# A change to a kernel

A Trainium2 kernel in raw Bass. Each change is traced through the code before it is run; then its result is given, and at the end why.

## The inputs

The reference program's inputs, by name, type and shape:

~~~text
L0_attn_x: float32 [8, 512, 128]
L0_attn_Wq: float32 [128, 128]
L0_attn_bq: float32 [128]
L0_attn_Wk: float32 [128, 128]
L0_attn_bk: float32 [128]
L0_attn_Wv: float32 [128, 128]
L0_attn_bv: float32 [128]
L0_attn_temperature: float32 [16, 1, 1]
L0_ffn_wqkv: float32 [2, 128, 1536]
L0_ffn_q_scale: float32 [2, 64]
L0_ffn_k_scale: float32 [2, 64]
L0_ffn_wo: float32 [2, 512, 128]
L0_ffn_ln_g: float32 [2, 128]
L0_ffn_ln_b: float32 [2, 128]
L0_ffn_w1: float32 [2, 128, 682]
L0_ffn_b1: float32 [2, 682]
L0_ffn_w2: float32 [2, 341, 128]
L0_ffn_b2: float32 [2, 128]
L0_c: float32 [8, 128]
L0_wmod: float32 [128, 768]
~~~

## The kernel

This version passes the check below. Parts that the changes do not touch are left out, as marked.

~~~python
from contextlib import ExitStack
import numpy as np
import concourse.bass as bass
from concourse import mybir
F32 = mybir.dt.float32
F32R = mybir.dt.float32r
BF16 = mybir.dt.bfloat16
ALU = mybir.AluOpType
ACT = mybir.ActivationFunctionType
AX = mybir.AxisListType
P = 128
B, T, D = 8, 512, 128
J = T // P
HA, DA = 16, 8
HQ = 4
L = 2
H, DH, W = 8, 64, 64
INNER = H * DH
PAIRS = H // 2
NW = T // W
HID = (D * 4 * 2) // 3
CH = [P, P, HID - 2 * P]
# ... lines 23 to 25 left out
MASKED = -3.0e38
# ... lines 27 to 33 stand in the diff
AT_UNITS = [(p, g) for p in range(PAIRS) for g in range(2)]
NU = len(AT_UNITS)
# ... lines 36 to 66 stand in the diff
    names = list(UNITS_AFTER)
    if place not in UNITS_AFTER:
# ... lines 69 to 76 left out
GROUPS = [(hh, j) for hh in range(HQ) for j in range(J)]
# ... lines 78 to 83 stand in the diff
def build(nc, x, wmod, wqkv1, wqkv, wo, w1, w2, cols_in, rows_in_, rotary, out):
    with ExitStack() as ctx:
        def sb(name, shape, dt=F32):
            return ctx.enter_context(nc.sbuf_tensor(name, shape, dt))
        def sem(name):
            return ctx.enter_context(nc.semaphore(name))
# ... lines 90 to 96 left out
        bq_col, temp_col = cols[:, 0:1], cols[:, 1:2]
# ... lines 98 to 100 left out
        c_col = cols[:, N_COLS - B:N_COLS]
        rows = sb("rows", [P, 2 * D + 2 * L * DH])
        bk_bc, bv_bc = rows[:, 0:D], rows[:, D:2 * D]
        scale_bc = rows[:, 2 * D:].rearrange("p (w l d) -> p l w d", w=2, l=L)
# ... lines 105 to 114 stand in the diff
        var1, logs1, rstd1, tmp1 = (sb(n, [P, J]) for n in ("var1", "logs1", "rstd1", "tmp1"))
        var_e, logs, rstd0, tmp4 = (sb(n, [P, J]) for n in ("var_e", "logs", "rstd0", "tmp4"))
        qT = sb("qT", [D, J, P])
        hi, lo = sb("hi", [P, 2, J, D], F32R), sb("lo", [P, 2, J, D], F32R)
        k_rows = sb("k_rows", [P, HQ, HQ, T], F32R)
# ... lines 120 to 134 stand in the diff
        sq, sinp = rot_work[:, 0:2], rot_work[:, 2:4]
# ... lines 136 to 146 stand in the diff
        q_bd = sb("q_bd", [P, PAIRS, NW, 2, W])
# ... lines 148 to 150 left out
        gated = prT[:, 0]
        wmod_sb = work[:, 0:6 * D]
        banks = [ctx.enter_context(nc.psum_tensor(f"bank{n}", [P, 512], F32)) for n in range(8)]
        O_BANK = banks[3]
        k_scr = nc.dram_tensor("k_scr", (HQ, HQ, 4, DA, T), F32)
        v_scr = nc.dram_tensor("v_scr", (HQ, HQ, 4, DA, T), F32)
        s_c, s_w, s_rot = sem("s_c"), sem("s_w"), sem("s_rot")
# ... lines 158 to 163 stand in the diff
        a_free = [sem(f"a_free{n}") for n in range(A_BANKS)]
        a_chain = sem("a_chain")
        ln_chain, split_chain = sem("ln_chain"), sem("split_chain")
# ... lines 167 to 173 left out
        av_done = sem("av_done")
# ... lines 175 to 182 left out
        hs_low, hs_up = sem("hs_low"), sem("hs_up")
# ... lines 184 to 201 left out
        def passed(eng, s, n):
            eng.wait_ge(s, n + 1)
        def a_take(pe, b, step):
            k, n = a_at(step)
            passed(pe, a_free[k], b * A_PER + n)
            return banks[k], a_full[k]
        def a_see(eng, b, step):
            k, n = a_at(step)
            eng.wait_ge(a_full[k], b * A_PER + n + 1)
            return banks[k], a_free[k]
        def a_done(eng, b, step):
            k, n = a_at(step)
            passed(eng, a_free[k], b * A_PER + n + 1)
        def b_take(pe, b, step, *read):
            k, n = b_at(step)
            need = {k: n}
            for other in read:
                kk, m = b_at(other)
                need[kk] = max(need.get(kk, 0), m + 1)
            for kk, m in need.items():
                passed(pe, b_free[kk], b * B_PER + m)
            return banks[4 + k], b_full[k]
        def b_see(eng, b, step):
            k, n = b_at(step)
            eng.wait_ge(b_full[k], b * B_PER + n + 1)
            return banks[4 + k], b_free[k]
        def b_done(eng, b, *steps):
            need = {}
            for step in steps:
                k, n = b_at(step)
                need[k] = max(need.get(k, 0), n + 1)
            for k, n in need.items():
                passed(eng, b_free[k], b * B_PER + n)
        def stand(eng):
            eng.wait_ge(s_setup, 1)
        def y_done(eng, b, l, half):
            if half:
                b_done(eng, b, ("wo", l))
# ... lines 240 to 255 stand in the diff
            load(w2_sb[:], w2)
            for l in range(L):
# ... lines 258 to 265 stand in the diff
                    for t, part in enumerate(parts):
                        sp.dma_start(scr[:, :, t].rearrange("q h d s -> (q h) d s"),
                                     part[:, n].rearrange("p j f -> p (j f)").bitcast(F32)).then_inc(parts_out, 16)
                passed(sp, parts_out, b * 16 * 8 + 16 * 8)
                for hh in range(HQ):
                    sp.dma_start(k_rows[32 * hh:32 * hh + 32, hh].bitcast(F32),
# ... lines 272 to 278 stand in the diff
                sp.wait_ge(out_ready, b + 1)
                sp.dma_start(out[b].rearrange("(p j) f -> p j f", j=J), gated).then_inc(stored, 16)
            def batch(b, prep=None):
# ... lines 282 to 286 left out
                    b_shift_v(b, l)
# ... lines 288 to 294 stand in the diff
            a_parts(1)
            with sp.Fori(0, B - 2) as b:
# ... lines 297 to 301 left out
        def _(pool):
            pool.memset(ident[:], 0.0).then_inc(s_zero, 1)
            pool.wait_ge(s_zero, 1)
            pool.affine_select(out=ident[:], in_=ident[:], compare_op=ALU.not_equal, fill=1.0, base=0,
                               pattern=[[-1, P]], channel_multiplier=1).then_inc(s_ident, 1)
            pool.wait_ge(s_ident, 1)
            pool.tensor_copy(ident_h[:], ident[:]).then_inc(s_ident, 1)
# ... lines 309 to 321 stand in the diff
                pool.tensor_tensor(qk[:, i, w, :], qk[:, i, w, :], sinp[:, n % 2, :], ALU.add).then_inc(rot_sum, 1)
# ... lines 323 to 332 left out
                        b_probs(b, l, u)
# ... lines 334 to 353 stand in the diff
                               bias=bq_col).then_inc(free, 1)
# ... lines 355 to 362 left out
            def b_rsqrt(b, l):
                act.wait_ge(b_var, b * L + l + 1)
                act.activation(logs2[:], var2[:], ACT.Ln).then_inc(b_log, 1)
                act.wait_ge(b_log, b * L + l + 1)
                act.activation(rstd02[:], logs2[:], ACT.Exp, scale=-0.5).then_inc(b_rstd, 1)
            def b_enter_rsqrt(b):
                act.wait_ge(x2_var, b + 1)
                act.activation(logs1[:], var1[:], ACT.Ln).then_inc(x2_log, 1)
# ... lines 371 to 386 stand in the diff
                passed(act, ss_ready, (b * L + l) * 2 * J + max(n - 1, 0))
# ... lines 388 to 401 left out
            def b_values(b, l, i):
                bank, free = b_see(act, b, ("v", l, i))
                act.activation(v_al[:, i, :], bank[:], ACT.Copy).then_inc(free, 1)
# ... lines 405 to 413 left out
            def b_probsT(b, l, u):
# ... lines 415 to 419 left out
                act.activation(prT[:, u % 2], bank[:].rearrange("p (w n) -> p w n", w=4), ACT.Copy).then_inc(free, 1)
            def b_ln(b, l):
                bank, free = b_see(act, b, ("lnT", l))
# ... lines 423 to 451 stand in the diff
                        if u < NU:
                            b_exp(b, l, u)
                        a_units(nxt, "scores", l, u)
                        if u >= PT_LAG:
# ... lines 456 to 486 stand in the diff
            batch(B - 1)
        @block.vector
        def _(dve):
# ... lines 490 to 506 left out
            for s in credited:
# ... lines 508 to 550 stand in the diff
                link(last)
                dve.tensor_copy(var, ident[:, 0:J])
                for j in range(J):
                    last = dve.bn_aggr(mv[:, j, :], stats[:, j, :])
                link(last)
                dve.tensor_scalar(var, mv[:, :, 1], LN_EPS, None, ALU.add).then_inc(ready, 1)
# ... lines 557 to 560 left out
            def normalize(dst, src, mv, rstd):
                for j in range(J):
                    last = dve.tensor_scalar(dst[:, j, :], src[:, j, :], mv[:, j, 0:1], rstd[:, j:j + 1],
                                             ALU.subtract, ALU.mult)
# ... lines 565 to 571 stand in the diff
                dve.wait_ge(a_rstd, b + 1)
                newton(var_e[:], rstd0[:], tmp4[:], ln_link)
                normalize(xn, x_sb[:, b % X_SLOTS], mv, rstd0).then_inc(xn_ready, 1)
                ln_end()
# ... lines 576 to 594 left out
                dve.tensor_reduce(neg_max[:, n:n + 1], bank[:], AX.X, ALU.max, negate=True).then_inc(max_ready, 1)
# ... lines 596 to 607 stand in the diff
                dve.tensor_tensor(xn, O_BANK[:].rearrange("p (j f) -> p j f", j=J),
                                  gate_bc[:, 0, b, :].unsqueeze(1).broadcast_to([P, J, D]),
                                  ALU.mult).then_inc(o_read, 1)
# ... lines 611 to 614 left out
            def b_enter_var(b):
                enter_start(b)
                stand(dve)
                dve.wait_ge(x2_ready, b + 1)
                var_of(x_sb[:, b % X_SLOTS], stats1, mv1, var1[:], enter_link, x2_var)
            def b_enter_normalize(b):
                dve.wait_ge(x2_rstd, b + 1)
                newton(var1[:], rstd1[:], tmp1[:], enter_link)
                normalize(xn2, x_sb[:, b % X_SLOTS], mv1, rstd1).then_inc(xn2_ready, 1)
# ... lines 624 to 630 stand in the diff
                dve.wait_ge(sq_ready, k + 1)
                bank, free = b_see(dve, b, ("qk"[w], l, i))
# ... lines 633 to 642 left out
            def b_norm(b, l):
# ... lines 644 to 647 left out
                for i in range(J):
                    passed(dve, rot_sum, (b * L + l) * 2 * J + 2 * i + 2)
                    v = qk[:, i].rearrange("p w (h d) -> p (w h) d", h=H)
                    dve.tensor_tensor(v, v, rn[:, i].rearrange("p w h -> p (w h)").unsqueeze(2)
                                      .broadcast_to([P, 2 * H, DH]), ALU.mult).then_inc(qk_ready, 1)
            def b_heads(b, l, i):
                bank, free = b_see(dve, b, ("qT", l, i))
                dve.wait_ge(q_low, (b * L + l) * J + i + 1)
# ... lines 656 to 662 stand in the diff
                dve.tensor_reduce(neg2[:, u, :], bank[:].rearrange("p (w n) -> p w n", w=4), AX.X, ALU.max,
# ... lines 664 to 667 left out
            def b_heads_out(b, l, u):
# ... lines 669 to 673 left out
                dve.tensor_copy(dst[W:P], src[W:P, :, 1, :]).then_inc(free, 1)
# ... lines 675 to 681 stand in the diff
# ... lines 682 to 685 left out
            def b_ln(b, l):
# ... lines 687 to 690 left out
                normalize(hn, src, mv2, rstd02).then_inc(free, 1)
            def b_up(b, l, k):
# ... lines 693 to 710 stand in the diff
# ... lines 711 to 716 left out
            def a_units(b, *place):
                for n in units_after(*place) if b is not None else ():
                    a_unit(b, n)
            def a_finish(b):
# ... lines 721 to 740 stand in the diff
# ... lines 741 to 748 left out
                        if l == L - 1 and u == NU and nxt is not None:
# ... lines 750 to 786 stand in the diff
            batch(B - 1)
        @block.tensor
# ... lines 789 to 816 stand in the diff
                    bank, full = a_take(pe, b, step)
                    for j in range(J):
                        last = pe.matmul(bank[:, D * j:D * (j + 1)], hT[:, j, :], w, start=True, stop=True)
                    last.then_inc(full, 1)
# ... lines 821 to 827 left out
            def a_values(b, g):
                hh, j = GROUPS[g]
                pe.wait_ge(qz_ready, b * len(GROUPS) + g + 1)
# ... lines 831 to 846 stand in the diff
            def b_project(b, l, i, w):
                bank, full = b_take(pe, b, ("qkv"[w], l, i))
                pe.matmul(bank[:], hs[:, P * i:P * (i + 1)], wqkv_sb[:, l, INNER * w:INNER * (w + 1)],
                          start=True, stop=True).then_inc(full, 1)
            def b_heads(b, l, i):
                pe.wait_ge(qk_ready, (b * L + l) * J + i + 1)
                for w in range(2):
# ... lines 854 to 856 left out
                    last.then_inc(full, 1)
            def b_scores(b, l, u):
# ... lines 859 to 865 stand in the diff
                    last = pe.matmul(bank[:, 2 * W * w:2 * W * (w + 1)], q_bd[:, p, n].rearrange("p h t -> p (h t)"),
                                     kT[:, p, W * n:W * n + 2 * W], start=False, stop=(w == 3))
                last.then_inc(full, 1)
            def b_probsT(b, l, u):
# ... lines 870 to 873 left out
                last.then_inc(full, 1)
            def b_values(b, l, u):
                p, g = AT_UNITS[u]
# ... lines 877 to 884 stand in the diff
                    last = pe.matmul(bank[:, P * w:P * (w + 1)], v[:, P * p:P * (p + 1)], prT[:, u % 2, w, :],
                                     start=True, stop=True)
                last.then_inc(full, 1)
# ... lines 888 to 892 left out
            def b_ln_in(b, l):
                hs_wait(b, l, 1)
                bank, full = b_take(pe, b, ("tok", l))
                for i in range(J):
                    last = pe.transpose(bank[:, P * i:P * (i + 1)], hs[:, P * i:P * (i + 1)], ident[:])
                last.then_inc(full, 1)
# ... lines 899 to 907 left out
            def b_down(b, l):
                bank, full = b_take(pe, b, ("w2", l), *(("up", l, k) for k in range(3)))
                for k in range(3):
                    last = pe.matmul(bank[:], w2_sb[0:CH[k], l, k, :], up[k][0:CH[k]], start=(k == 0), stop=(k == 2))
# ... lines 912 to 922 stand in the diff
                if n >= HQ - 1 + LAG and (n - (HQ - 1 + LAG)) % HQ == 0:
                    a_values(b, (n - (HQ - 1 + LAG)) // HQ)
            def a_units(b, *place):
                for n in units_after(*place) if b is not None else ():
                    if n == 0:
                        a_begin(b)
                    a_unit(b, n)
# ... lines 930 to 932 left out
            def a_finish(b):
# ... lines 934 to 953 stand in the diff
                        a_units(nxt, "scores", l, u)
# ... lines 955 to 959 left out
                        if l == L - 1 and u == NU and nxt is not None:
# ... lines 961 to 985 stand in the diff
# ... lines 986 to 1001 left out
    w2 = np.zeros((L, 3 * P, D), np.float32)
# ... lines 1003 to 1015 left out
    half = np.arange(0, DH, 2, dtype=np.float32)
# ... lines 1017 to 1020 left out
    base = (half + np.float32(0.4 * DH)) / np.float32(1.4 * DH)
    power = (t - T // 2) / np.float32(W // 2)
    scale = base[None, :].astype(np.float32) ** power[:, None]
    scale = np.concatenate([scale, scale], -1).astype(np.float64)
    sign = np.where(np.arange(DH) < DH // 2, -1.0, 1.0)
# ... lines 1026 to 1030 left out
def kernel(**inputs):
# ... lines 1032 to 1035 left out
    for name, a in laid_out(inputs).items():
        a = np.ascontiguousarray(a)
        arrays[f"in_{name}"] = a
        args.append(nc.dram_tensor(f"in_{name}", a.shape, mybir.dt.from_np(a.dtype), kind="ExternalInput").ap())
# ... lines 1040 to 1043 left out
~~~

## The check

Each version is built for the chip and then run in the instruction-level simulator with its race detector on. The run must end, and the outputs must be finite and agree with the reference within bounds. A version can fail by a data race, a semaphore race, a deadlock, NaN or inf, wrong values, a read of memory that it has not written, or a refusal by the build. The simulator fills memory that was never written with NaN and refuses most reads of bytes that still belong to an earlier tile.

## Change 1, to the kernel above

~~~diff
--- before.py
+++ after.py
@@ -27,7 +27,7 @@
 EXP_LN = "natural_log_exp_and_others"
 A_BANKS = 3
 A_UNITS = [(hh, j, q) for hh in range(HQ) for j in range(J) for q in range(HQ)]
-A_ORDER = [("xT", 0), ("xT", 1), "qT", "k", "v"] + A_UNITS
+A_ORDER = ["xT", "qT", "k", "v"] + A_UNITS + ["x2T"]
 A_USE = {s: i for i, s in enumerate(A_ORDER)}
 A_PER = len(A_ORDER) // A_BANKS
 B_BANKS = 4
@@ -36,31 +36,30 @@
 PT_LAG, AV_LAG = 2, 3
 PR_SLOTS = 3
 def b_order():
-    out = [("x2T", 0), ("x2T", 1)]
+    out = []
     for l in range(L):
         for i in range(J):
-            out += [("q", l, i), ("k", l, i)]
+            out += [("q", l, i), ("k", l, i), ("v", l, i)]
         for i in range(J):
             out += [("qT", l, i), ("kT", l, i)]
-        out += [("v", l, i) for i in range(J)]
         for n in range(NU + AV_LAG):
             for name, lag in (("sim", 0), ("pT", PT_LAG), ("av", AV_LAG)):
                 if 0 <= n - lag < NU:
                     out.append((name, l, n - lag))
         out += [("wo", l), ("tok", l), ("lnT", l)]
-        for c in range(3):
-            out += [("gate", l, c), ("up", l, c)]
-        out.append(("w2", l))
-    return out + [("yT", 0), ("yT", 1)]
-UNITS_AFTER = {("enter",): 3}
+        out += [(name, l, c) for name in ("gate", "up") for c in range(3)] + [("w2", l)]
+    return out + [("yT", j) for j in range(J)]
+UNITS_AFTER = {}
 for _l in range(L):
+    if _l:
+        UNITS_AFTER.update({("rotate", _l, n): 1 for n in (3, 7)})
     UNITS_AFTER["norm", _l] = 4
-    UNITS_AFTER.update({("heads", _l, i): 1 for i in range(J)})
-    UNITS_AFTER.update({("v", _l, i): 1 for i in range(J)})
+    UNITS_AFTER.update({("heads", _l, i): 2 for i in range(J)})
     UNITS_AFTER.update({(s, _l, n): 1 for n in range(7 + _l) for s in ("scores", "values")})
-    UNITS_AFTER["wo", _l] = 0 if _l else 2
-    UNITS_AFTER["ln", _l] = 0 if _l else 3
-    UNITS_AFTER["down", _l] = 0 if _l else 2
+    if _l == 0:
+        UNITS_AFTER["wo", _l] = 2
+        UNITS_AFTER["ln", _l] = 3
+        UNITS_AFTER["up", _l] = 3
 LEAD = 1
 LAG = 3
 def units_after(*place):
@@ -78,6 +77,7 @@
 E_RING = 3
 X_SLOTS = 3
 N_W = 6
+QZ_SLOTS = 2
 N_COLS = 2 + 3 * L + 6 * L + B
 LN_CHAIN = 2 + 3
 B_CHAIN = (LN_CHAIN + 3) * L
@@ -105,10 +105,10 @@
         rot = sb("rot", [P, L, J, 2, 2, DH])
         gate_bc = sb("gate_bc", [P, 2, B, D])
         mod_col = sb("mod_col", [D, B, 4])
-        cT = sb("cT", [D, 3, B])
+        cT = sb("cT", [D, 2, B])
         ident = sb("ident", [P, P])
         ident_h = sb("ident_h", [P, P], BF16)
-        mask = sb("mask", [P, 8 * 2 * W], BF16)
+        mask = sb("mask", [P, 5 * 2 * W], BF16)
         x_sb = sb("x_sb", [P, X_SLOTS, J, D])
         stats, mv = sb("stats", [P, J, 6]), sb("mv", [P, J, 2])
         stats1, mv1 = sb("stats1", [P, J, 6]), sb("mv1", [P, J, 2])
@@ -120,15 +120,16 @@
         v_rows = sb("v_rows", [P, HQ, T], F32R)
         neg_max = sb("neg_max", [P, len(A_UNITS)])
         z = sb("z", [P, len(A_UNITS)])
-        rz = sb("rz", [P, len(A_UNITS)])
+        rz = sb("rz", [P, 2 * HQ])
         E = sb("E", [P, E_RING, HQ, T])
         kf = E[:, 0, 0:2, :].rearrange("p n (j f) -> p n j f", j=J)
         hT = E[:, 0, 2, :].rearrange("p (j n) -> p j n", j=J)
         xn = E[:, 0, 3, :].rearrange("p (j f) -> p j f", j=J)
-        qz = sb("qz", [P, HQ, J, HQ, 32])
+        qz = sb("qz", [P, HQ, QZ_SLOTS, HQ, 32])
         stats2, mv2 = sb("stats2", [P, J, 6]), sb("mv2", [P, J, 2])
         var2, logs2, rstd02, tmp2 = (sb(n, [P, J]) for n in ("var2", "logs2", "rstd02", "tmp2"))
         y = sb("y", [D, T])
+        y_in = sb("y_in", [D, T])
         hs = sb("hs", [D, T])
         rot_work = sb("rot_work", [P, 4, INNER])
         xn2 = rot_work[:, 0].rearrange("p (j f) -> p j f", j=J)
@@ -136,11 +137,11 @@
         pr = rot_work[:, 0:PR_SLOTS].rearrange("p s (w n) -> p s w n", w=4)
         work = sb("work", [P, 2 * J * INNER])
         qk = work[:, :].rearrange("p (i w n) -> p i w n", i=J, w=2)
-        v_al = work[:, 0:J * INNER].rearrange("p (i n) -> p i n", i=J)
+        v_al = sb("v_al", [P, J, INNER])
         v_sh = work[:, J * INNER:].rearrange("p (i n) -> p i n", i=J)
         hn = work[:, 0:T].rearrange("p (i n) -> p i n", i=J)
         h2T = work[:, T:2 * T]
-        gel = [work[:, (2 + n) * T:(3 + n) * T] for n in range(2)]
+        gel = [work[:, n * T:(n + 1) * T] for n in (2, 3, 0)]
         up = [work[:, (4 + n) * T:(5 + n) * T] for n in range(3)]
         ss, rn, nt, nlog = (sb(n, [P, J, 2, H]) for n in ("ss", "rn", "nt", "nlog"))
         kT = sb("kT", [P, PAIRS, W + T])
@@ -158,6 +159,7 @@
         s_zero, s_ident, s_mask = sem("s_zero"), sem("s_ident"), sem("s_mask")
         s_mask_done, s_mask_both = sem("s_mask_done"), sem("s_mask_both")
         s_silexp, s_sil, s_mod, s_setup = sem("s_silexp"), sem("s_sil"), sem("s_mod"), sem("s_setup")
+        s_gates = sem("s_gates")
         s_chain = sem("s_chain")
         x_loaded = sem("x_loaded")
         a_full = [sem(f"a_full{n}") for n in range(A_BANKS)]
@@ -240,16 +242,21 @@
             elif l:
                 b_done(eng, b, ("w2", l - 1))
             else:
-                b_done(eng, b, ("x2T", 0), ("x2T", 1))
+                a_done(eng, b, "x2T")
+        def y_of(l, half):
+            return y if l or half else y_in
         block = ctx.enter_context(nc.Block())
         @block.sync
         def _(sp):
             def load(dst, src, s=s_w):
                 sp.dma_start(dst, src).then_inc(s, 16)
+            def a_load(b):
+                sp.dma_start(x_sb[:, b % X_SLOTS], x[b].rearrange("(p j) f -> p j f", j=J)).then_inc(x_loaded, 16)
             load(cols[:], cols_in, s_c)
             load(wmod_sb, wmod, s_c)
+            a_load(0)
+            load(rows[:], rows_in_.partition_broadcast(P))
             load(wqkv1_sb[:], wqkv1)
-            load(rows[:], rows_in_.partition_broadcast(P))
             load(wqkv_sb[:], wqkv)
             load(wo_sb[:], wo)
             load(w1_sb[:], w1)
@@ -258,8 +265,6 @@
                 load(rot[:, l], rotary, s_rot)
             sp.wait_ge(s_mask_done, 1)
             load(mask[W:P], mask[0:W], s_mask_both)
-            def a_load(b):
-                sp.dma_start(x_sb[:, b % X_SLOTS], x[b].rearrange("(p j) f -> p j f", j=J)).then_inc(x_loaded, 16)
             def a_parts(b):
                 for n, (scr, parts) in enumerate(((k_scr, (hi, hi, lo, lo)), (v_scr, (hi, lo, hi, lo)))):
                     sp.wait_ge(parts_ready, b * 2 + n + 1)
@@ -272,7 +277,7 @@
                                  k_scr[:, hh].rearrange("q t d s -> (t d) q s")).then_inc(rows_in, 16)
                 sp.dma_start(v_rows[:].bitcast(F32), v_scr[:].rearrange("q h t d s -> (h t d) q s")).then_inc(rows_in, 16)
             def b_shift_v(b, l):
-                b_done(sp, b, ("v", l, J - 1))
+                b_done(sp, b, ("kT", l, J - 1))
                 sp.dma_start(v_sh[W:P, :, :], v_al[0:W, :, :]).then_inc(v_shifted, 16)
                 sp.dma_start(v_sh[0:W, 1:J, :], v_al[W:P, 0:J - 1, :]).then_inc(v_shifted, 16)
             def b_store(b):
@@ -288,7 +293,6 @@
                 if prep is not None:
                     a_parts(prep)
                 b_store(b)
-            a_load(0)
             sp.wait_ge(x_loaded, 16)
             a_load(1)
             a_parts(0)
@@ -309,13 +313,14 @@
             pool.memset(mask[0:W], 0.0).then_inc(s_mask, 1)
             pool.wait_ge(s_mask, 1)
             pool.affine_select(out=mask[0:W], in_=mask[0:W], compare_op=ALU.is_ge, fill=MASKED, base=0,
-                               pattern=[[0, 8], [1, 2 * W]], channel_multiplier=-1).then_inc(s_mask, 1)
+                               pattern=[[0, 5], [1, 2 * W]], channel_multiplier=-1).then_inc(s_mask, 1)
             pool.wait_ge(s_mask, 2)
             pool.affine_select(out=mask[0:W], in_=mask[0:W], compare_op=ALU.is_ge, fill=MASKED, base=W,
-                               pattern=[[0, 8], [-1, 2 * W]], channel_multiplier=1).then_inc(s_mask, 1)
+                               pattern=[[0, 5], [-1, 2 * W]], channel_multiplier=1).then_inc(s_mask, 1)
             pool.wait_ge(s_mask, 3)
             pool.memset(mask[0:W, 0:W], MASKED).then_inc(s_mask_done, 1)
             pool.memset(k_rows[:].bitcast(F32), 0.0).then_inc(s_zero, 1)
+            pool.memset(q_bd[:], 0.0).then_inc(s_zero, 1)
             def b_rotary(b, l, n):
                 i, w = divmod(n, 2)
                 b_done(pool, b, ("qk"[w], l, i))
@@ -334,20 +339,17 @@
         @block.scalar
         def _(act):
             act.wait_ge(s_c, 32)
-            act.activation(cT[:, 1, :], c_col, ACT.Exp, scale=-1.0).then_inc(s_silexp, 1)
-            act.wait_ge(s_setup, 1)
-            act.wait_ge(s_w, 16 * N_W)
+            act.activation(cT[:, 0, :], c_col, ACT.Exp, scale=-1.0).then_inc(s_silexp, 1)
             def a_rsqrt(b):
                 act.wait_ge(a_var, b + 1)
                 act.activation(logs[:], var_e[:], ACT.Ln).then_inc(a_log, 1)
                 act.wait_ge(a_log, b + 1)
                 act.activation(rstd0[:], logs[:], ACT.Exp, scale=-0.5).then_inc(a_rstd, 1)
             def a_modulate(b):
-                for n in range(2):
-                    stand(act)
-                    bank, free = a_see(act, b, ("xT", n))
-                    act.activation(hT[:, 2 * n:2 * n + 2], bank[:, 0:2 * P].rearrange("p (j n) -> p j n", j=2),
-                                   ACT.Identity, scale=mod_col[:, b, 0:1], bias=mod_col[:, b, 1:2]).then_inc(free, 1)
+                stand(act)
+                bank, free = a_see(act, b, "xT")
+                act.activation(hT, bank[:].rearrange("p (j n) -> p j n", j=J), ACT.Identity,
+                               scale=mod_col[:, b, 0:1], bias=mod_col[:, b, 1:2]).then_inc(free, 1)
             def a_queries(b):
                 bank, free = a_see(act, b, "qT")
                 act.activation(qT[:], bank[:].rearrange("p (j n) -> p j n", j=J), ACT.Identity,
@@ -371,16 +373,14 @@
                 act.wait_ge(x2_log, b + 1)
                 act.activation(rstd1[:], logs1[:], ACT.Exp, scale=-0.5).then_inc(x2_rstd, 1)
             def b_enter(b):
-                y_rows = y[:].rearrange("f (p j) -> f j p", j=J)
-                for n in range(2):
-                    stand(act)
-                    bank, free = b_see(act, b, ("x2T", n))
-                    act.activation(y_rows[:, 2 * n:2 * n + 2], bank[:, 0:2 * P].rearrange("p (j n) -> p j n", j=2),
-                                   ACT.Identity, scale=mod_col[:, b, 2:3],
-                                   bias=mod_col[:, b, 3:4]).then_inc(free, 1)
+                y_rows = y_in[:].rearrange("f (p j) -> f j p", j=J)
+                stand(act)
+                bank, free = a_see(act, b, "x2T")
+                act.activation(y_rows, bank[:].rearrange("p (j n) -> p j n", j=J), ACT.Identity,
+                               scale=mod_col[:, b, 2:3], bias=mod_col[:, b, 3:4]).then_inc(free, 1)
             def b_shift(b, l, half):
                 y_done(act, b, l, half)
-                act.activation(hs[0:W, :], y[0:W, :], ACT.Copy).then_inc(hs_low, 1)
+                act.activation(hs[0:W, :], y_of(l, half)[0:W, :], ACT.Copy).then_inc(hs_low, 1)
             def b_square(b, l, n):
                 i, w = divmod(n, 2)
                 bank, _ = b_see(act, b, ("qk"[w], l, i))
@@ -423,29 +423,26 @@
                 act.activation(h2T, bank[:], ACT.Identity, scale=lng_col[l], bias=lnb_col[l]).then_inc(free, 1)
             def b_gelu(b, l, k):
                 bank, free = b_see(act, b, ("gate", l, k))
-                if k == 2:
-                    b_done(act, b, ("up", l, 0))
-                act.activation(gel[k % 2][0:CH[k]], bank[0:CH[k]], ACT.Gelu,
+                act.activation(gel[k][0:CH[k]], bank[0:CH[k]], ACT.Gelu,
                                bias=b1_col[l][1][k]).then_inc(free, 1)
             def a_units(b, *place):
                 for n in units_after(*place) if b is not None else ():
                     a_exp(b, n)
             def batch(b, nxt=None, prep=None):
                 act.preload_act_table_set(EXP_LN)
-                b_enter(b)
-                a_units(nxt, "enter")
                 for l in range(L):
-                    b_shift(b, l, 0)
+                    if l:
+                        b_shift(b, l, 0)
                     for n in range(2 * J):
                         b_square(b, l, n)
+                        if n % 2:
+                            b_values(b, l, n // 2)
+                        a_units(nxt, "rotate", l, n)
                     a_units(nxt, "norm", l)
                     b_norm(b, l)
                     for i in range(J):
                         b_heads(b, l, i)
                         a_units(nxt, "heads", l, i)
-                    for i in range(J):
-                        b_values(b, l, i)
-                        a_units(nxt, "v", l, i)
                     if l == L - 1 and prep is not None:
                         a_rsqrt(prep)
                     for u in range(NU + PT_LAG):
@@ -456,31 +453,39 @@
                             b_probsT(b, l, u - PT_LAG)
                         a_units(nxt, "values", l, u)
                     a_units(nxt, "wo", l)
+                    if l == L - 1 and nxt is not None:
+                        b_enter_rsqrt(nxt)
                     b_shift(b, l, 1)
+                    if l == L - 1 and nxt is not None:
+                        b_enter(nxt)
+                    b_rsqrt(b, l)
+                    a_units(nxt, "ln", l)
                     if l == L - 1 and prep is not None:
                         a_modulate(prep)
-                    if l == L - 1 and nxt is not None:
-                        b_enter_rsqrt(nxt)
-                    b_rsqrt(b, l)
-                    if l == L - 1 and prep is not None:
-                        a_queries(prep)
-                    a_units(nxt, "ln", l)
                     b_ln(b, l)
                     for k in range(3):
                         b_gelu(b, l, k)
                     if l < L - 1:
                         act.preload_act_table_set(EXP_LN)
-                    a_units(nxt, "down", l)
+                    a_units(nxt, "up", l)
+                if prep is not None:
+                    a_queries(prep)
+                if nxt is not None:
+                    b_shift(nxt, 0, 0)
             act.preload_act_table_set(EXP_LN)
             a_rsqrt(0)
+            act.wait_ge(s_setup, 1)
+            act.wait_ge(s_w, 16 * N_W)
             a_modulate(0)
             a_queries(0)
             for n in range(len(A_UNITS)):
                 a_exp(0, n)
             a_rsqrt(1)
+            b_enter_rsqrt(0)
+            b_enter(0)
             a_modulate(1)
             a_queries(1)
-            b_enter_rsqrt(0)
+            b_shift(0, 0, 0)
             with act.Fori(0, B - 2) as b:
                 batch(b, b + 1, b + 2)
             batch(B - 2, B - 1)
@@ -508,43 +513,48 @@
                 dve.sem_inc(s, 1)
             s_start(0)
             s_link(dve.memset(qz[:], 0.0))
-            s_link(dve.memset(q_bd[:], 0.0))
             s_link(dve.memset(kT[:, :, 0:W], 0.0))
             s_link(dve.memset(hs[W:P, 0:1], 0.0))
-            dve.wait_ge(s_silexp, 1)
-            s_link(dve.tensor_scalar(cT[:, 1, :], cT[:, 1, :], 1.0, None, ALU.add))
-            s_link(dve.reciprocal(cT[:, 2, :], cT[:, 1, :]))
-            dve.tensor_tensor(cT[:, 1, :], c_col, cT[:, 2, :], ALU.mult).then_inc(s_sil, 1)
-            dve.wait_ge(s_mod, 1)
-            m = banks[0][:, 0:4 * B].rearrange("p (m b) -> p m b", m=4)
-            s_link(dve.tensor_scalar(mod_col[:, :, 0], m[:, 0], 1.0, None, ALU.add))
-            s_link(dve.tensor_copy(mod_col[:, :, 1], m[:, 1]))
-            s_link(dve.tensor_scalar(mod_col[:, :, 2], m[:, 2], 1.0, None, ALU.add))
-            s_link(dve.tensor_copy(mod_col[:, :, 3], m[:, 3]))
-            for n in range(4):
-                s_link(dve.tensor_copy(gate_bc[:, :, 2 * n:2 * n + 2, :],
-                                       banks[1 + n][:].rearrange("p (b g f) -> p g b f", b=2, g=2)))
-            raw = gate_bc[:].rearrange("p g b f -> p (g b f)")
-            sign, size = (E[:, n].rearrange("p q s -> p (q s)") for n in range(2))
-            s_link(dve.tensor_scalar(sign, raw, 0.0, 2.0, ALU.is_ge, ALU.mult))
-            s_link(dve.scalar_tensor_tensor(size, raw, -1.0, raw, ALU.mult, ALU.max))
-            s_link(dve.tensor_scalar(size, size, 0.25, None, ALU.max))
-            s_link(dve.scalar_tensor_tensor(raw, sign, -1.0, size, ALU.add, ALU.mult))
-            dve.wait_ge(s_rot, 16 * L)
-            dve.wait_ge(s_w, 16 * N_W)
-            for l in range(L):
-                for w in range(2):
-                    sc = scale_bc[:, l, w, :]
-                    s_link(dve.tensor_tensor(rot[:, l, :, w, 0, :], rot[:, l, :, w, 0, :],
-                                             sc.unsqueeze(1).broadcast_to([P, J, DH]), ALU.mult))
-                    for a in range(2):
-                        r = rot[:, l, :, w, 1, 32 * a:32 * a + 32]
-                        s_link(dve.tensor_tensor(r, r, sc[:, 32 - 32 * a:64 - 32 * a].unsqueeze(1)
-                                                 .broadcast_to([P, J, 32]), ALU.mult))
-            dve.wait_ge(s_zero, 2)
-            dve.wait_ge(s_mask_both, 16)
-            dve.tensor_scalar(bk_bc, bk_bc, temp_col, None, ALU.mult).then_inc(s_setup, 1)
-            dve.wait_ge(s_setup, 1)
+            def silu():
+                dve.wait_ge(s_silexp, 1)
+                s_link(dve.tensor_scalar(cT[:, 0, :], cT[:, 0, :], 1.0, None, ALU.add))
+                s_link(dve.reciprocal(cT[:, 1, :], cT[:, 0, :]))
+                dve.tensor_tensor(cT[:, 0, :], c_col, cT[:, 1, :], ALU.mult).then_inc(s_sil, 1)
+            def modulation():
+                dve.wait_ge(s_mod, 1)
+                m = banks[0][:, 0:4 * B].rearrange("p (m b) -> p m b", m=4)
+                s_link(dve.tensor_scalar(mod_col[:, :, 0], m[:, 0], 1.0, None, ALU.add))
+                s_link(dve.tensor_copy(mod_col[:, :, 1], m[:, 1]))
+                s_link(dve.tensor_scalar(mod_col[:, :, 2], m[:, 2], 1.0, None, ALU.add))
+                s_link(dve.tensor_copy(mod_col[:, :, 3], m[:, 3]))
+                dve.wait_ge(s_zero, 3)
+                dve.wait_ge(s_mask_both, 16)
+                dve.wait_ge(s_w, 16 * N_W)
+                dve.tensor_scalar(bk_bc, bk_bc, temp_col, None, ALU.mult).then_inc(s_setup, 1)
+                dve.wait_ge(s_setup, 1)
+            def gates():
+                dve.wait_ge(s_gates, 1)
+                for n in range(4):
+                    s_link(dve.tensor_copy(gate_bc[:, :, 2 * n:2 * n + 2, :],
+                                           banks[4 + n][:].rearrange("p (b g f) -> p g b f", b=2, g=2)))
+                raw = gate_bc[:].rearrange("p g b f -> p (g b f)")
+                sign = rot_work[:].rearrange("p n f -> p (n f)")
+                size = work[:, J * INNER:]
+                s_link(dve.tensor_scalar(sign, raw, 0.0, 2.0, ALU.is_ge, ALU.mult))
+                s_link(dve.scalar_tensor_tensor(size, raw, -1.0, raw, ALU.mult, ALU.max))
+                s_link(dve.tensor_scalar(size, size, 0.25, None, ALU.max))
+                s_link(dve.scalar_tensor_tensor(raw, sign, -1.0, size, ALU.add, ALU.mult))
+            def tables():
+                dve.wait_ge(s_rot, 16 * L)
+                for l in range(L):
+                    for w in range(2):
+                        sc = scale_bc[:, l, w, :]
+                        s_link(dve.tensor_tensor(rot[:, l, :, w, 0, :], rot[:, l, :, w, 0, :],
+                                                 sc.unsqueeze(1).broadcast_to([P, J, DH]), ALU.mult))
+                        for a in range(2):
+                            r = rot[:, l, :, w, 1, 32 * a:32 * a + 32]
+                            s_link(dve.tensor_tensor(r, r, sc[:, 32 - 32 * a:64 - 32 * a].unsqueeze(1)
+                                                     .broadcast_to([P, J, 32]), ALU.mult))
             def var_of(src, stats, mv, var, link, ready):
                 for j in range(J):
                     last = dve.bn_stats(stats[:, j, :], src[:, j, :])
@@ -565,7 +575,8 @@
                 return last
             def a_var_of(b):
                 ln_start(b)
-                stand(dve)
+                if not isinstance(b, int):
+                    stand(dve)
                 dve.wait_ge(x_loaded, 16 * b + 16)
                 var_of(x_sb[:, b % X_SLOTS], stats, mv, var_e[:], ln_link, a_var)
             def a_normalize(b):
@@ -596,12 +607,14 @@
             def a_weigh(b, g):
                 hh, j = GROUPS[g]
                 a_done(dve, b, A_UNITS[HQ * g + HQ - 1])
-                a_link(dve.reciprocal(rz[:, HQ * g:HQ * g + HQ], z[:, HQ * g:HQ * g + HQ]))
+                a_link(dve.reciprocal(rz[:, HQ * (g % 2):HQ * (g % 2) + HQ], z[:, HQ * g:HQ * g + HQ]))
                 if g == 0:
                     a_done(dve, b, "qT")
-                dve.tensor_tensor(qz[:, hh, j, :, DA * hh:DA * hh + DA],
+                if j >= QZ_SLOTS:
+                    passed(dve, av_done, b * len(GROUPS) + g - QZ_SLOTS + 1)
+                dve.tensor_tensor(qz[:, hh, j % QZ_SLOTS, :, DA * hh:DA * hh + DA],
                                   qT[:, j, :].rearrange("p (q h d) -> p q h d", q=HQ, h=HQ)[:, :, hh, :],
-                                  rz[:, HQ * g:HQ * g + HQ].unsqueeze(2).broadcast_to([P, HQ, DA]),
+                                  rz[:, HQ * (g % 2):HQ * (g % 2) + HQ].unsqueeze(2).broadcast_to([P, HQ, DA]),
                                   ALU.mult).then_inc(qz_ready, 1)
             def a_residual(b):
                 passed(dve, av_done, b * len(GROUPS) + len(GROUPS))
@@ -624,7 +637,7 @@
                 enter_end()
             def b_shift(b, l, half):
                 y_done(dve, b, l, half)
-                dve.tensor_copy(hs[W:P, 1:T], y[W:P, 0:T - 1]).then_inc(hs_up, 1)
+                dve.tensor_copy(hs[W:P, 1:T], y_of(l, half)[W:P, 0:T - 1]).then_inc(hs_up, 1)
             def b_rotate(b, l, n):
                 i, w = divmod(n, 2)
                 k = (b * L + l) * 2 * J + n
@@ -656,7 +669,7 @@
                 dve.tensor_copy(q_bd[W:P, :, 2 * i:2 * i + 2, 1, :],
                                 bank[:].rearrange("p (c w t) -> p c w t", c=PAIRS, w=2)[W:P]).then_inc(free, 1)
             def b_pad_v(b, l):
-                b_see(dve, b, ("v", l, 0))
+                b_see(dve, b, ("kT", l, J - 1))
                 dve.memset(v_sh[0:W, 0, :], 0.0).then_inc(v_pad, 1)
             def b_max(b, l, u):
                 bank, _ = b_see(dve, b, ("sim", l, u))
@@ -675,7 +688,7 @@
             def b_residual(b, l):
                 bank, free = b_see(dve, b, ("wo", l))
                 y_read(dve, b, l, 0)
-                dve.tensor_tensor(y[:], bank[:], y[:], ALU.add).then_inc(free, 1)
+                dve.tensor_tensor(y[:], bank[:], y_of(l, 0)[:], ALU.add).then_inc(free, 1)
             def y_read(dve, b, l, half):
                 dve.wait_ge(hs_low, (b * L + l) * 2 + half + 1)
                 dve.wait_ge(hs_up, (b * L + l) * 2 + half + 1)
@@ -693,18 +706,16 @@
                 bank, free = b_see(dve, b, ("up", l, k))
                 b_done(dve, b, ("gate", l, k))
                 dve.scalar_tensor_tensor(up[k][0:CH[k]], bank[0:CH[k]], b1_col[l][0][k],
-                                         gel[k % 2][0:CH[k]], ALU.add, ALU.mult).then_inc(free, 1)
+                                         gel[k][0:CH[k]], ALU.add, ALU.mult).then_inc(free, 1)
             def b_down(b, l):
                 bank, free = b_see(dve, b, ("w2", l))
                 y_read(dve, b, l, 1)
                 dve.scalar_tensor_tensor(y[:], bank[:], b2_col[l], y[:], ALU.add, ALU.add).then_inc(free, 1)
             def b_out(b):
-                for n in range(2):
-                    bank, free = b_see(dve, b, ("yT", n))
-                    dve.tensor_tensor(gated[:, 2 * n:2 * n + 2], bank[:, 0:2 * P].rearrange("p (j f) -> p j f", j=2),
-                                      gate_bc[:, 1, b, :].unsqueeze(1).broadcast_to([P, 2, D]),
-                                      ALU.mult).then_inc(free, 1)
-                b_done(dve, b, ("yT", 0), ("yT", 1))
+                for j in range(J):
+                    bank, free = b_see(dve, b, ("yT", j))
+                    dve.tensor_tensor(gated[:, j], bank[:, 0:P], gate_bc[:, 1, b, :], ALU.mult).then_inc(free, 1)
+                b_done(dve, b, *(("yT", j) for j in range(J)))
                 dve.tensor_tensor(gated, gated, x_sb[:, b % X_SLOTS], ALU.add).then_inc(out_ready, 1)
                 b_end()
             def a_unit(b, n):
@@ -721,20 +732,19 @@
                 for n in range(len(A_UNITS), len(A_UNITS) + LAG):
                     a_unit(b, n)
             def batch(b, nxt=None, prep=None):
-                a_units(nxt, "enter")
                 b_start(b)
                 for l in range(L):
-                    b_shift(b, l, 0)
+                    if l:
+                        b_shift(b, l, 0)
                     for n in range(2 * J):
                         b_rotate(b, l, n)
+                        a_units(nxt, "rotate", l, n)
                     a_units(nxt, "norm", l)
                     b_norm(b, l)
                     for i in range(J):
                         b_heads(b, l, i)
                         a_units(nxt, "heads", l, i)
                     b_pad_v(b, l)
-                    for i in range(J):
-                        a_units(nxt, "v", l, i)
                     if l == L - 1 and prep is not None:
                         a_var_of(prep)
                     for u in range(NU + AV_LAG):
@@ -750,37 +760,43 @@
                             a_finish(nxt)
                     if l == L - 1 and nxt is not None:
                         a_residual(nxt)
-                        if prep is not None:
-                            a_normalize(prep)
+                        b_enter_var(nxt)
                     a_units(nxt, "wo", l)
                     b_residual(b, l)
                     b_shift(b, l, 1)
                     if l == L - 1 and nxt is not None:
-                        b_enter_var(nxt)
+                        b_enter_normalize(nxt)
                     b_ln_var(b, l)
-                    if l == L - 1 and nxt is not None:
-                        b_enter_normalize(nxt)
+                    if l == L - 1 and prep is not None:
+                        a_normalize(prep)
                     a_units(nxt, "ln", l)
                     b_ln(b, l)
+                    if l == L - 1 and nxt is not None:
+                        b_shift(nxt, 0, 0)
                     if l == L - 1 and prep is not None:
                         a_split(prep)
                     for k in range(3):
                         b_up(b, l, k)
-                    a_units(nxt, "down", l)
                     b_down(b, l)
+                    a_units(nxt, "up", l)
                 b_out(b)
+            silu()
             a_var_of(0)
             a_normalize(0)
+            modulation()
             a_split(0)
+            gates()
+            tables()
             for n in range(len(A_UNITS)):
                 a_unit(0, n)
             a_var_of(1)
             a_finish(0)
             a_residual(0)
+            b_enter_var(0)
+            b_enter_normalize(0)
             a_normalize(1)
-            b_enter_var(0)
+            b_shift(0, 0, 0)
             a_split(1)
-            b_enter_normalize(0)
             with dve.Fori(0, B - 2) as b:
                 batch(b, b + 1, b + 2)
             batch(B - 2, B - 1)
@@ -789,28 +805,25 @@
         def _(pe):
             pe.wait_ge(s_c, 32)
             pe.wait_ge(s_sil, 1)
-            sil = cT[:, 1, :]
+            sil = cT[:, 0, :]
             for n, m in enumerate((1, 0, 4, 3)):
-                pe.matmul(banks[0][:, B * n:B * (n + 1)], wmod_sb[:, D * m:D * (m + 1)], sil, start=True, stop=True)
-            for b in range(B):
-                for n, m in enumerate((2, 5)):
-                    o = (b % 2) * 2 * D + n * D
-                    last = pe.matmul(banks[1 + b // 2][:, o:o + D], sil[:, b:b + 1].broadcast_to([D, P]),
-                                     wmod_sb[:, D * m:D * (m + 1)], start=True, stop=True)
+                last = pe.matmul(banks[0][:, B * n:B * (n + 1)], wmod_sb[:, D * m:D * (m + 1)], sil, start=True, stop=True)
             last.then_inc(s_mod, 1)
-            pe.wait_ge(s_setup, 1)
-            pe.wait_ge(s_w, 16 * N_W)
-            pe.wait_ge(s_ident, 2)
+            def gate_rows():
+                for b in range(B):
+                    for n, m in enumerate((2, 5)):
+                        o = (b % 2) * 2 * D + n * D
+                        last = pe.matmul(banks[4 + b // 2][:, o:o + D], sil[:, b:b + 1].broadcast_to([D, P]),
+                                         wmod_sb[:, D * m:D * (m + 1)], start=True, stop=True)
+                last.then_inc(s_gates, 1)
             def a_transpose(b):
                 pe.wait_ge(xn_ready, b + 1)
-                for n in range(2):
-                    bank, full = a_take(pe, b, ("xT", n))
-                    for j in range(2):
-                        last = pe.transpose(bank[:, P * j:P * (j + 1)], xn[:, 2 * n + j, :], ident[:])
-                    last.then_inc(full, 1)
+                bank, full = a_take(pe, b, "xT")
+                for j in range(J):
+                    last = pe.transpose(bank[:, P * j:P * (j + 1)], xn[:, j, :], ident[:])
+                last.then_inc(full, 1)
             def a_project(b):
-                for n in range(2):
-                    a_done(pe, b, ("xT", n))
+                a_done(pe, b, "xT")
                 bank, full = a_take(pe, b, "qT")
                 pe.matmul(bank[:], wq_sb, E[:, 0, 2, :], start=True, stop=True).then_inc(full, 1)
                 for step, w in (("k", wk_sb), ("v", wv_sb)):
@@ -831,16 +844,15 @@
                 if g == 0:
                     passed(pe, o_read, b)
                 for q in range(HQ):
-                    last = pe.matmul(O_BANK[32 * q:32 * q + 32, :], qz[:, hh, j, q, :], E[:, g % E_RING, q, :],
+                    last = pe.matmul(O_BANK[32 * q:32 * q + 32, :], qz[:, hh, j % QZ_SLOTS, q, :], E[:, g % E_RING, q, :],
                                      start=(g == 0), stop=(g == len(GROUPS) - 1))
                 last.then_inc(av_done, 1)
             def b_enter(b):
                 pe.wait_ge(xn2_ready, b + 1)
-                for n in range(2):
-                    bank, full = b_take(pe, b, ("x2T", n))
-                    for j in range(2):
-                        last = pe.transpose(bank[:, P * j:P * (j + 1)], xn2[:, 2 * n + j, :], ident[:])
-                    last.then_inc(full, 1)
+                bank, full = a_take(pe, b, "x2T")
+                for j in range(J):
+                    last = pe.transpose(bank[:, P * j:P * (j + 1)], xn2[:, j, :], ident[:])
+                last.then_inc(full, 1)
             def hs_wait(b, l, half):
                 pe.wait_ge(hs_low, (b * L + l) * 2 + half + 1)
                 pe.wait_ge(hs_up, (b * L + l) * 2 + half + 1)
@@ -859,7 +871,7 @@
                 p, g = AT_UNITS[u]
                 tiles = [(s, l, 2 * g + i) for s in ("qT", "kT") for i in range(2)] if u < 2 else []
                 bank, full = b_take(pe, b, ("sim", l, u), *tiles)
-                pe.matmul(bank[:], ident_h[:], mask[:, (1 if g else 0) * 512:(2 if g else 1) * 512],
+                pe.matmul(bank[:], ident_h[:], mask[:, 2 * W * g:2 * W * (g + 4)],
                           start=True, stop=False)
                 for w in range(4):
                     n = 4 * g + w
@@ -877,8 +889,7 @@
                 if u == 0:
                     pe.wait_ge(v_shifted, (b * L + l + 1) * 32)
                     pe.wait_ge(v_pad, b * L + l + 1)
-                tiles = [("v", l, i) for i in range(J)] if u == 0 else []
-                bank, full = b_take(pe, b, ("av", l, u), ("pT", l, u), *tiles)
+                bank, full = b_take(pe, b, ("av", l, u), ("pT", l, u))
                 for w in range(4):
                     n = 4 * g + w
                     v = v_al[:, n // 2] if n % 2 else v_sh[:, n // 2]
@@ -912,11 +923,9 @@
                 last.then_inc(full, 1)
             def b_leave(b):
                 y_rows = y[:].rearrange("f (p j) -> f j p", j=J)
-                for n in range(2):
-                    bank, full = b_take(pe, b, ("yT", n), ("w2", L - 1))
-                    for j in range(2):
-                        last = pe.transpose(bank[:, P * j:P * (j + 1)], y_rows[:, 2 * n + j, :], ident[:])
-                    last.then_inc(full, 1)
+                for j in range(J):
+                    bank, full = b_take(pe, b, ("yT", j), ("w2", L - 1))
+                    pe.transpose(bank[:, 0:P], y_rows[:, j, :], ident[:]).then_inc(full, 1)
             def a_unit(b, n):
                 if n + LEAD < len(A_UNITS):
                     a_scores(b, n + LEAD)
@@ -934,20 +943,17 @@
                 for n in range(len(A_UNITS), len(A_UNITS) + LAG):
                     a_unit(b, n)
             def batch(b, nxt=None, prep=None):
-                b_enter(b)
-                a_units(nxt, "enter")
                 for l in range(L):
                     hs_wait(b, l, 0)
                     for i in range(J):
-                        for w in range(2):
+                        for w in range(3):
                             b_project(b, l, i, w)
+                            if w < 2:
+                                a_units(nxt, "rotate", l, 2 * i + w)
                     a_units(nxt, "norm", l)
                     for i in range(J):
                         b_heads(b, l, i)
                         a_units(nxt, "heads", l, i)
-                    for i in range(J):
-                        b_project(b, l, i, 2)
-                        a_units(nxt, "v", l, i)
                     for u in range(NU + AV_LAG):
                         if u < NU:
                             b_scores(b, l, u)
@@ -961,25 +967,33 @@
                             a_finish(nxt)
                     b_project_out(b, l)
                     a_units(nxt, "wo", l)
+                    if l == L - 1 and nxt is not None:
+                        b_enter(nxt)
+                    b_ln_in(b, l)
                     if l == L - 1 and prep is not None:
                         a_transpose(prep)
-                    b_ln_in(b, l)
-                    if l == L - 1 and prep is not None:
-                        a_project(prep)
                     a_units(nxt, "ln", l)
                     b_ln_out(b, l)
                     for k in range(3):
                         b_hidden(b, l, k, 1)
+                    if l == L - 1 and prep is not None:
+                        a_project(prep)
+                    for k in range(3):
                         b_hidden(b, l, k, 0)
-                    a_units(nxt, "down", l)
+                    a_units(nxt, "up", l)
                     b_down(b, l)
                 b_leave(b)
+            pe.wait_ge(s_ident, 2)
             a_transpose(0)
+            pe.wait_ge(s_setup, 1)
+            pe.wait_ge(s_w, 16 * N_W)
             a_project(0)
+            gate_rows()
             a_begin(0)
             for n in range(len(A_UNITS)):
                 a_unit(0, n)
             a_finish(0)
+            b_enter(0)
             a_transpose(1)
             a_project(1)
             with pe.Fori(0, B - 2) as b:
~~~

### Trace

1. Hunks, in order.
- `A_ORDER`: one xT, x2T moved to the A ring's end.
- `b_order`: v beside q and k; gates before ups; four yT.
- `UNITS_AFTER`: new places "rotate" and "up"; "enter", "v" and "down" gone.
- Buffers: cT 2 rows, mask 5 blocks, rz 8 wide, qz two slots, new `y_in`, own `v_al`, gel[2] on work[0:T], new `s_gates`.
- SP: x load 0 early, rows load earlier, v shift gated on kT.
- Pool: mask pattern, and the q_bd memset.
- ACT: setup waits moved after `a_rsqrt(0)`; single modulate and enter; new batch order.
- DVE: setup split into `silu`, `modulation`, `gates`, `tables`, with `a_var_of(0)` and `a_normalize(0)` between; qz slots; new batch order.
- PE: gate rows on banks 4 to 7; `a_transpose(0)` before the s_setup wait; new batch order.

2. Ring sizes. A: 4 + 64 + 1 = 69, A_PER 23. B: each layer 12 + 8 + 24 + 3 + 6 + 1 = 54, so 108 + 4 = 112, 28 per bank. Units: layer 0 gives 4 + 8 + 14 + 2 + 3 + 3 = 34, layer 1 gives 2 + 4 + 8 + 16 = 30, total 64. All divide and cover.

3. Mask. g=0 reads columns 0:512, g=1 reads 128:640, and the tile has 5*128 = 640 columns. Only block 0 carries the memset of `mask[0:W, 0:W]`. In bounds and right.

4. Space. v_al adds 8192 bytes and y_in 2048; qz returns 4096, mask 768, rz 224, cT 32: net +5120 per partition. Several declarations are left out, so the total cannot be formed.

5. qz slots. Group g with j=2 writes slot 0, last read by group g-2. `passed(dve, av_done, b * len(GROUPS) + g - QZ_SLOTS + 1)` requires groups 0 to g-2 finished. For j below 2 the older reader is the previous batch, closed by `a_residual`'s wait. The two rz slots are protected by the linked reciprocal of g-1, which follows the multiply of g-2 on the in-order Vector queue.

6. y_in. ACT writes it for the next batch in layer 1; the last reader is `b_residual(b, 0)`. ACT's `b_shift(b, 0, 1)` waited `b_done(eng, b, ("wo", l))`, the increment of that residual. The early DVE write of hs comes after `b_ln(b, 1)`, whose tok bank was full only once PE had transposed hs. Both hold.

7. gel[2] shares bytes with hn. Gate 2's bank is full only after lnT was read by ACT, hence after PE read hn. It holds.

8. Start of DVE. The sequence is the qz, kT and hs memsets, `silu()`, `a_var_of(0)`. Its `stand(dve)` is now skipped because b is the int 0. What does `var_of` read? `dve.tensor_copy(var, ident[:, 0:J])`. Pool writes ident by `pool.memset(ident[:], 0.0)` and then `affine_select`. Which DVE wait precedes the copy? `s_silexp` comes from ACT, behind the SP loads on s_c. `x_loaded` comes from SP. The link waits are DVE's own. a_var and s_silexp carry nothing from Pool. The first printed wait on Pool is `dve.wait_ge(s_zero, 3)` inside `modulation()`, later. Formerly all of this stood behind s_setup, which had followed the s_zero and mask waits. The helpers' bodies at 490 to 506 are left out, but the printed lines give no order between Pool's ident writes and this DVE read. The engines are unsynchronized without a semaphore, as the Trainium skill's Architecture page states. This is a data race.

9. Bank 0. PE writes modulation sums to `banks[0][:, B * n:B * (n + 1)]` and increments s_mod. It then waits s_ident 2 and runs `a_transpose(0)`, which waits `xn_ready` 1 and a_take of xT. xT is index 0, so by the ring's form bank 0 (a_at itself is left out), and the credit comes from `dve.sem_inc(s, 1)` before `s_start(0)`. DVE increments xn_ready at the end of `a_normalize(0)`, and only afterwards does `modulation()` read `m = banks[0][:, 0:4 * B]`. The s_setup wait on PE stands after the transposes. So the write of columns 0:128 and the read of columns 0:32 are unordered. The Trainium skill's PSUM page calls TensorE write with VectorE read on one bank and quadrant a collision. A second race, and a possible source of wrong mod_col.

10. Rest of setup. `gates()` reads banks 4 to 7 after s_gates; B-ring work comes far later. Its scratch is rot_work and work[2048:4096], while wmod_sb is work[0:768], so nothing overlaps. s_zero reaches 3 with q_bd, which DVE waits for. N_W = 6 matches rows, wqkv1, wqkv, wo, w1 and w2.

11. Order of engines at "up", layer 0. Units before it: 4+8+14+2+3 = 31, so units 31, 32, 33. PE runs `a_units(nxt, "up", l)` before `b_down`; with LEAD = 1 it takes scores of 32, 33 and 34. Unit 34 has ring index 38, bank 2, previous user index 35, unit 31. That bank is freed by the exp of unit 31, which needs DVE's maximum. DVE runs `b_down(b, l)` first, waiting for w2, and only then `a_units(nxt, "up", l)`. PE would wait on unit 31 and DVE on w2. DVE's a_unit body is left out, but no begin step is printed that would take a maximum early. This looks like a deadlock in batch 0, well after the prologue.

12. Remaining places. In layer 1 PE order is x2T(nxt), tok, xT(prep), lnT, gates, project(prep), ups. Each take's previous bank user is freed earlier: wo by the residual, tok by `b_ln`, lnT by ACT. `a_queries(prep)` is needed only by the next batch. "rotate" units fall at n = 3 and 7 on all three engines alike.

13. Weighing. Two unordered pairs lie in the prologue: ident between Pool and DVE, and bank 0 between PE and DVE. Neither depends on timing for a detector that follows semaphore order. The cycle of step 11 is met only in batch 0. The forecast is that the race detector reports first, most likely on ident or bank 0, with the deadlock as the alternative.

Verdict before the run: it fails with a data race (chance of passing: 4 in 100).

### Result

The version failed with a data race.

~~~text
RaceCondition: Single-core race (core 0)
READ(ident) without proper synchronization with prior op WRITE(ident) which is Pool instruction #7, but this READ is only synchronized with Pool instructions through #4.
Prior Instruction I-196 :  PL TensorScalarAffineSelect out=[dt.float32@ident_set:[[128, 128], [1, 128]]] in=[R[Pool_val_1065353216_197], dt.float32@ident_set:[[128, 128], [1, 128]]] base=0 pattern=[[-1, 128]] channel_multiplier=1 compare_op=AluOpType.not_equal fill_value=nan  update:S[s_ident]++1
Current Instruction I-2306 : DVE TensorCopy wait:S[ln_chain]>=1 out=[dt.float32@var_e_set:[[4, 128], [1, 4]]] in=[dt.float32@ident_set:[[128, 128], [1, 4]]] 
~~~

## Trying a fix

Step 8 found it: Pool instruction #7 (I-196) is the ident write, and DVE's copy I-2306 is ordered only through Pool's #4. A wait on s_ident before a_var_of(0) supplies the order. The patch also mends step 9's bank 0 pair and step 11's cycle.

~~~diff
--- before.py
+++ after.py
@@ -523,5 +523,5 @@
             def modulation():
                 dve.wait_ge(s_mod, 1)
-                m = banks[0][:, 0:4 * B].rearrange("p (m b) -> p m b", m=4)
+                m = O_BANK[:, 0:4 * B].rearrange("p (m b) -> p m b", m=4)
                 s_link(dve.tensor_scalar(mod_col[:, :, 0], m[:, 0], 1.0, None, ALU.add))
                 s_link(dve.tensor_copy(mod_col[:, :, 1], m[:, 1]))
@@ -778,8 +778,9 @@
                     for k in range(3):
                         b_up(b, l, k)
+                    a_units(nxt, "up", l)
                     b_down(b, l)
-                    a_units(nxt, "up", l)
                 b_out(b)
             silu()
+            dve.wait_ge(s_ident, 2)
             a_var_of(0)
             a_normalize(0)
@@ -808,5 +809,5 @@
             sil = cT[:, 0, :]
             for n, m in enumerate((1, 0, 4, 3)):
-                last = pe.matmul(banks[0][:, B * n:B * (n + 1)], wmod_sb[:, D * m:D * (m + 1)], sil, start=True, stop=True)
+                last = pe.matmul(O_BANK[:, B * n:B * (n + 1)], wmod_sb[:, D * m:D * (m + 1)], sil, start=True, stop=True)
             last.then_inc(s_mod, 1)
             def gate_rows():
~~~

Pool raises s_ident to 2 without needing DVE, so the wait adds no cycle. The modulation sums now lie in O_BANK, whose next writer on PE, a_values(0, 0), stands behind s_setup, hence behind DVE's reads. DVE takes its "up" units before w2, as PE does. No space is added. The left-out helpers and chain counts remain the main risk, with a further hidden race in the reordered batch possible. Chance of passing: 80 in 100.

The patched version passed the check.

The run confirms that the message is gone and that nothing else fails in the simulator; the patched version was not run on a chip. The wait cures the race. Count 1 of `s_ident` would cover the float copy; 2 also makes DVE wait for Pool's `ident_h`. The patch gives up `b_down` ahead of DVE's "up" units; moving PE's `b_down` up would likely serve too. No run tested the bank 0 and "up" hunks alone.

## Why change 1 failed

The rule comes from the Trainium skill's Architecture page: a read on one engine of bytes that another engine writes needs a semaphore path. In the first kernel, DVE's waits on `s_zero` and `s_mask_both` before `s_setup` covered ident, since `s_mask_done` follows Pool's own `s_ident` wait.

On a chip this pair harms nothing. The copied value is dead, because `tensor_scalar(var, mv[:, :, 1], LN_EPS, ...)` overwrites `var` before anything uses it.

The trace in hindsight. The forecast before the run was right, and step 8 decided it, though it did not remark that the copied value is dead. The counts recompute: 69/23, 112/28, 64 units, +5120 bytes. The failing run settles only the ident pair. Steps 9 and 11 stay untested on their own: the patched version mends both together with ident. Both rest on the left-out `a_at`, and step 11 also on the unprinted DVE `a_unit`: unit 34 at ring index 38 shares bank 2 with unit 31 at index 35 if the ring is modulo 3, which is likely.

To carry over. When work is hoisted above a set-up barrier or skips its wait, list every operand it reads or writes, including those of spacer copies with dead results, and every PSUM bank it reuses. For each one that another engine or a DMA also touches, with a write on at least one side, find the remaining semaphore path that orders the two. For one PSUM bank and quadrant, two reads by different engines need one as well.
